# A change to a kernel

A Trainium2 kernel in raw Bass. Each change is traced through the code before it is run; then its result is given, and at the end why.

## The inputs

From the reference program:

~~~python
kernel_name = 'mk_vit_tower_cls_d1_tok_img1024_r4_9eadd8'
~~~

The reference program's inputs, by name, type and shape:

~~~text
x: float32 [8, 256, 256, 1]
cls_tok: float32 [1, 1, 256]
L0_tok_Wa: float32 [1024, 1]
L0_tok_ba: float32 [1]
L0_tok_Wd1: float32 [3072, 3]
L0_tok_bd1: float32 [3]
L0_tok_Wd2: float32 [12288, 3]
L0_tok_bd2: float32 [3]
L0_tok_Wd3: float32 [49152, 3]
L0_tok_bd3: float32 [3]
L0_attn_W_qkv: float32 [4, 256, 3072]
L0_attn_W_r: float32 [4, 256, 1024]
L0_attn_W_o: float32 [4, 1024, 256]
L0_attn_u: float32 [16, 64]
L0_attn_v: float32 [16, 64]
L0_attn_ln1_g: float32 [4, 256]
L0_attn_ln1_b: float32 [4, 256]
L0_attn_W_ff1: float32 [4, 256, 1024]
L0_attn_b_ff1: float32 [4, 1024]
L0_attn_W_ff2: float32 [4, 1024, 256]
L0_attn_b_ff2: float32 [4, 256]
L0_attn_ln2_g: float32 [4, 256]
L0_attn_ln2_b: float32 [4, 256]
L0_ffn_macro_w: float32 [256, 4]
L0_ffn_micro_w: float32 [4, 256, 2]
L0_ffn_gate_w: float32 [8, 256, 512]
L0_ffn_up_w: float32 [8, 256, 512]
L0_ffn_down_w: float32 [8, 512, 256]
~~~

## The kernel

This version passes the check below. Parts that the changes do not touch are left out, as marked.

~~~python
from contextlib import ExitStack
import numpy as np
import concourse.bass as bass
from concourse import mybir
F32 = mybir.dt.float32
F16 = mybir.dt.float16
I32 = mybir.dt.int32
ALU = mybir.AluOpType
ACT = mybir.ActivationFunctionType
AX = mybir.AxisListType
P = 128
B = 8
IMG = 256
D = IMG
KC = D // P
S = IMG + 1
CLS = IMG
L, H, DH, DF = 4, 16, 64, 1024
HD = H * DH
NP = HD // P
QT = 2
FC = DF // P
EPS = 1e-5
WS = 16.0
NT = B * QT + 1
E_N, E_F, E_G, E_K = 8, 512, 4, 2
# ... lines 27 to 33 stand in the diff
SPLIT = 256
G1, B1, G2, B2, BF2, BF1 = 0, 2, 4, 6, 8, 10
PAR_COLS = 18
BF1W = PAR_COLS
PAR_ALL = BF1W + FC
def class_row(h, copy):
    return 32 * (h // 4) + 4 * copy + h % 4
def const_arrays():
    pos = np.arange(S - 1, -1, -1, dtype=np.float32)
    freq = (np.float32(1.0) / np.power(np.float32(10000.0), np.arange(0, D, 2, dtype=np.float32) / np.float32(D))).astype(np.float32)
    ang = pos[:, None] * freq[None, :]
    r = np.concatenate([np.sin(ang), np.cos(ang)], axis=-1).astype(np.float32)
    r = np.concatenate([r[1:], r[:1]], axis=0)
    rT = np.ascontiguousarray(r.T.reshape(KC, P, S).transpose(1, 0, 2))
    p = np.arange(P)
    head = 2 * np.arange(NP)[None, :] + (p[:, None] >= DH)
    hmask = np.zeros((P, NP, 32), np.float32)
    for copy in range(3):
        for i in range(4):
            hmask[:, :, 4 * copy + i] = head % 4 == i
    sel = np.zeros((P, NP, P), np.float16)
    for c in range(NP):
        for m in range(P):
            for copy in range(2):
                sel[class_row(2 * c + (m >= DH), copy), c, m] = 1.0
    lo_row = (p[:, None] % 32 // 4 == 1).astype(np.float32)
# ... lines 60 to 66 stand in the diff
        sb = lambda n, s, d=F32: ctx.enter_context(nc.sbuf_tensor(n, s, d))
        used = []
        def sem(n):
            used.append(ctx.enter_context(nc.semaphore(n)))
            return used[-1]
        img = sb("img", [P, B, 8, 64])
        wd = [sb("wd_l1", [P, 384, 3]), sb("wd_l2", [P, 96, 3]), sb("wd_l3", [P, 24, 3])]
        wa = sb("wa", [P, 8])
        bias = sb("gate_bias", [P, 10])
        scale = sb("gate_scale", [P, 10])
# ... lines 77 to 87 left out
        xt = sb("xt", [P, NT, D])
# ... lines 89 to 93 left out
        hmask = sb("hmask", [P, NP, 32])
# ... lines 95 to 100 left out
        bank = [ctx.enter_context(nc.psum_tensor(f"ta{i}", [P, 512], F32)) for i in range(8)]
        ident, W, u16, wm, rT2, kr16, sel, res_w, par_all, par, cc = (keep[k] for k in (
            "ident", "w", "u16", "wm", "rT2", "kr16", "sel", "res_w", "par_all", "par", "cc"))
        img_in, wd_in, small_in = sem("img_in"), sem("wd_in"), sem("small_in")
        dve = sem("dve_step")
        const_ok, part_ok, tot_ok, logit_ok, exp_ok, rec_ok = map(sem, (
            "const_ok", "part_ok", "tot_ok", "logit_ok", "exp_ok", "rec_ok"))
        h0_out, h0_in, var_ok, ln_ok, y0_ok, xn_ok = map(sem, (
            "h0_out", "h0_in", "var_ok", "ln_ok", "y0_ok", "xn_ok"))
        tr_ok, hi_ok, lo_ok, hd_out = map(sem, ("tr_ok", "hi_ok", "lo_ok", "hd_out"))
        w_in = [sem(f"w_in{i}") for i in range(NS)]
        w_hi, w_scaled, w_lo, w_lo_v, w_centred = map(sem, ("w_hi", "w_scaled", "w_lo", "w_lo_v", "w_centred"))
        set_in, pool_step, kr_done, kr_ok, cc_done, cc_ok = map(sem, (
# ... lines 114 to 121 left out
        def _(sp):
# ... lines 123 to 127 left out
            sp.dma_start(ident[:, :], io["c_ident"]).then_inc(small_in, 16)
# ... lines 129 to 148 left out
        def _(pool):
            n = [0]
            def step(ins):
                ins.then_inc(pool_step, 1)
                n[0] += 1
                pool.wait_ge(pool_step, n[0])
            pool.memset(ones[:, :], 1.0).then_inc(const_ok, 1)
            for a, b_, v in ((0, 1, -0.125), (1, 4, 0.125), (4, 7, 0.25), (7, 10, 0.5)):
                pool.memset(scale[:, a:b_], v).then_inc(const_ok, 1)
# ... lines 158 to 168 left out
            for i in range(BY_POOL):
                t, c = wst[:, i % NS, :], slice(i * 2048, (i + 1) * 2048)
                pool.wait_ge(w_hi, i + 1)
                pool.tensor_tensor(W[:, 1, c], t, W[:, 0, c], ALU.subtract).then_inc(w_lo, 1)
        @block.scalar
        def _(act):
# ... lines 175 to 181 left out
            def weights_hi(i):
# ... lines 183 to 186 left out
                if i < BY_POOL:
                    act.activation(t, t, ACT.Copy, scale=WS).then_inc(w_scaled, 1)
                    act.wait_ge(w_scaled, i + 1)
                    act.activation(hi, t, ACT.Copy).then_inc(w_hi, 1)
                else:
                    act.activation(hi, t, ACT.Copy, scale=WS).then_inc(w_hi, 1)
# ... lines 193 to 203 left out
            for j in range(NP):
                act.wait_ge(kr_done, j + 1)
                act.activation(kr16[:, j, :], bank[4 + j % 2][:, 0:S], ACT.Copy).then_inc(kr_ok, 1)
            act.wait_ge(cc_done, 1)
            act.activation(cc[:, :], bank[2][:, 0:S], ACT.Copy).then_inc(cc_ok, 1)
# ... lines 209 to 213 left out
            act.activation(rstd[:, 1, :], rstd[:, 0, :], ACT.Exp, scale=-0.5).then_inc(y0_ok, 1)
            for b in range(B + 1):
# ... lines 216 to 220 left out
                act.activation(dst, src, ACT.Copy).then_inc(hi_ok, 1)
        @block.vector
        def _(v):
            n = [0]
            def step(ins, wait=True):
                ins.then_inc(dve, 1)
                n[0] += 1
                if wait:
                    v.wait_ge(dve, n[0])
            def centre_weights(i):
# ... lines 231 to 234 left out
                v.tensor_tensor(t, t, wmean[:, :].unsqueeze(2).broadcast_to([P, CJ, SPLIT]), ALU.add).then_inc(w_centred, 1)
            def split_weights(i):
# ... lines 237 to 240 left out
                v.scalar_tensor_tensor(W[:, 1, c], wst[:, i % NS, :], WS, W[:, 0, c],
                                       ALU.mult, ALU.subtract).then_inc(w_lo_v, 1)
# ... lines 243 to 275 left out
            v.tensor_tensor(z3, z3, top[:, :, :].unsqueeze(3).broadcast_to([P, B, 3, 3]), ALU.subtract).then_inc(logit_ok, 1)
# ... lines 277 to 320 left out
            for b in range(B + 1):
# ... lines 322 to 327 left out
                v.tensor_tensor(dst, src, hi, ALU.subtract).then_inc(lo_ok, 1)
# ... lines 329 to 362 left out
def load_tokens(sp, io, rows, done):
# ... lines 364 to 366 left out
    sp.dma_start(rows[0:B, NT - 1, :], io["h0c"]).then_inc(done, 16)
def layer_norm_rows(v, step, x, out, stats, mv, rstd, var_ok, y0_ok):
    rows = lambda t: P if t < NT - 1 else B
# ... lines 370 to 384 left out
class At:
    def __init__(self, eng, g):
        self.eng, self.g, self.kept = eng, g, {}
    def __call__(self, per, off):
        if isinstance(self.g, int):
            return per * self.g + off
        if per not in self.kept:
            self.kept[per] = self.eng.snap(self.g * per)
        return self.kept[per] + off if off else self.kept[per]
    def put(self, reg, per, off):
        value = self(per, off)
        if isinstance(value, int):
            return value
        self.eng.reg_mov(reg, value)
        return reg
    def prepare(self, *pers):
        for per in pers:
            self(per, 0)
VBD_COPY = H * HD + H * DH
# ... lines 404 to 406 left out
def vbd_diagonal(vbd, copy):
    first = copy * VBD_COPY
# ... lines 409 to 411 left out
        self.first, self.last, self.last_layer = first, last, last_layer
# ... lines 413 to 449 left out
def attention_stage(nc, io, keep):
    with ExitStack() as ctx:
        sb = lambda n, s, d=F32: ctx.enter_context(nc.sbuf_tensor(n, s, d))
        sem = lambda n: ctx.enter_context(nc.semaphore(n))
        W, ident, hcls, u16, wm, rT2, kr16, sel, res_w, par_all, par, cc = (keep[k] for k in (
# ... lines 455 to 476 left out
        lo_row = sb("lo_row", [P, 1])
        ecol = sb("ecol", [P, QT, P])
        pt = sb("pt", [P, H, 2, QT, S], F16)
        hid = pt[:, 0:4, :, :, :].rearrange("p h t k s -> p (h t k s)").rearrange("p (t f s) -> p t f s", t=2, f=FC)
# ... lines 481 to 494 left out
        bank = [ctx.enter_context(nc.psum_tensor(f"bk{i}", [P, 512], F32)) for i in range(8)]
        class_rows = lambda t: t.rearrange("p k (j w) -> p k j w", w=32)[:, :, :, 0:4].rearrange("p k j i -> p j i k")
        by_quad = lambda t: t.rearrange("p (j i) k -> p j i k", i=4)
        const_ok = sem("const_ok2")
        lo_row_in = sem("lo_row_in")
        zero_out, hin_in, hres_in, vbd_in, stack_in, hd_out, vbd_out, cc_out, cb_in = map(sem, (
            "zero_out", "hin_in", "hres_in", "vbd_in", "stack_in", "hd_out2", "vbd_out", "cc_out", "cb_in"))
        w_sem = {n: sem(n) for n in ("w_qk_in", "w_v_in", "w_r_in", "w_o_in", "w_1_in", "w_2_in")}
        vcls_done, kr_done, cc_done, proj_done, v_done = map(sem, ("vcls_done", "kr_done", "cc_done", "proj_done", "v_done"))
        cs_done, s_done, t_done, clst_done, key_done = map(sem, ("cs_done", "s_done", "t_done", "clst_done", "key_done"))
        rb_done, o_done, wo_done, var1_done, ff1_done, ff2_done, var2_done = map(sem, (
            "rb_done", "o_done", "wo_done", "var1_done", "ff1_done", "ff2_done", "var2_done"))
        vcls_hi, kr_ok, q_ok, v_hi, ecol_ok = map(sem, ("vcls_hi", "kr_ok", "q_ok", "v_hi", "ecol_ok"))
        e_ok, ec_ok, p_hi, pc_hi, key_hi, rb_ok, o_hi = map(sem, ("e_ok", "ec_ok", "p_hi", "pc_hi", "key_hi", "rb_ok", "o_hi"))
        sq1_ok, ln1_ok, y1_ok, z1_hi, relu_ok, ff1_hi = map(sem, ("sq1_ok", "ln1_ok", "y1_ok", "z1_hi", "relu_ok", "ff1_hi"))
        sq2_ok, ln2_ok, y2_ok, z2_hi = map(sem, ("sq2_ok", "ln2_ok", "y2_ok", "z2_hi"))
        cc_ok, vcls_lo, k_ok, v_lo = map(sem, ("cc_ok", "vcls_lo", "k_ok", "v_lo"))
        qbd_ok, sc_ok, s_ok, p_lo, pc_lo, rs_ok, key_lo, on_ok, o_lo = map(sem, (
# ... lines 513 to 524 left out
        TERMS = ((0, 0), (0, 1), (1, 0))
# ... lines 526 to 541 left out
        def _(sp):
# ... lines 543 to 548 left out
            count = sp.alloc_register("sp_count")
            def hold(signal, n):
                if not isinstance(n, int):
                    sp.reg_mov(count, n)
                    n = count
                sp.wait_ge(const_ok, CONST)
                sp.wait_ge(signal, n)
# ... lines 556 to 560 left out
            def stack(at, part):
# ... lines 562 to 565 left out
                for a in range(2):
                    rows = slice(64 * a, 64 * a + 64)
# ... lines 568 to 594 left out
            def body(at, l, b, kind):
                n0 = chunks_before(at, l, kind)
                at1 = At(sp, at.g + 1)
# ... lines 598 to 668 left out
        def _(pool):
            count, count2 = pool.alloc_register("pool_count"), pool.alloc_register("pool_count2")
# ... lines 671 to 741 left out
            def body(at, l, b, kind):
                at1 = At(pool, at.g + 1)
# ... lines 744 to 762 left out
        def _(pe):
            mm = pe.matmul
            count = pe.alloc_register("pe_count")
# ... lines 766 to 819 left out
            first = At(pe, 0)
# ... lines 821 to 827 left out
            def body(at, l, b, kind):
                at1 = At(pe, at.g + 1)
# ... lines 830 to 840 left out
                for h in range(H):
                    for qt in range(QT):
# ... lines 843 to 846 left out
                        mm(bank[qt][:, 0:S], q, kl[:, h, :], start=False, stop=True).then_inc(s_done, 1)
# ... lines 848 to 897 left out
                for c in range(NP):
# ... lines 899 to 905 left out
                    mm(bank[RB[c % 2]][:, 0:S], sel[:, c, :], pkr[:, 1, :], start=True, stop=True).then_inc(rb_done, 1)
                    mm(bank[OB[c % 3]][:, 0:S], vbd[:, c * P:(c + 1) * P], pkr[:, 0, :], start=False, stop=True).then_inc(o_done, 1)
# ... lines 908 to 933 left out
                for j in range(FC):
                    if kind.next and 1 <= j <= 2:
                        pe.wait_ge(v_lo, at1(4, j))
# ... lines 937 to 955 left out
        def _(act):
# ... lines 957 to 962 left out
            def v_part(at, u):
                act.wait_ge(v_done, at(4, u + 1))
                tt, half = divmod(u, 2)
                act.activation(vs[:, 0, tt, half * 512:half * 512 + 512], bank[VB[u]][:, :], ACT.Copy).then_inc(v_hi, 1)
            def class_v(atl):
                for half in range(2):
                    act.wait_ge(vcls_done, atl(2, half + 1))
                    act.activation(vcl[:, 0, half * 512:half * 512 + 512], bank[6 + half][0:B, :], ACT.Copy).then_inc(vcls_hi, 1)
            def first_rstd(var_done, n, bk, log_ok, y_ok):
                act.wait_ge(var_done, n)
                act.activation(y[:, :], bank[bk][:, 0:S], ACT.Ln, bias=eps[:, 0:1]).then_inc(log_ok, 1)
                act.wait_ge(log_ok, n)
                act.activation(y[:, :], y[:, :], ACT.Exp, scale=-0.5).then_inc(y_ok, 1)
            def ln2_hi(at):
                act.wait_ge(hd_out, at(16, -16))
                for k in range(KC):
                    act.wait_ge(z2_ok, at(2, k - 1))
                    act.activation(hout[:, 0, k, :], x[:, k, :], ACT.Copy).then_inc(z2_hi, 1)
# ... lines 981 to 989 left out
            first = At(act, 0)
# ... lines 991 to 998 left out
            def p_part(at, h):
                act.wait_ge(t_done, at(16, h + 1))
                act.activation(pt[:, h, 0, :, 0:IMG], bank[2 + h % 2][:, :].rearrange("p (k s) -> p k s", k=QT), ACT.Copy).then_inc(p_hi, 1)
            def o_part(at, c):
                act.wait_ge(on_ok, at(8, c + 1))
                act.activation(o2[:, 0, c, :], x[:, c % 2, :], ACT.Copy).then_inc(o_hi, 1)
            def body(at, l, b, kind):
                at1, atl, atl1 = At(act, at.g + 1), At(act, l), At(act, l + 1)
                act.wait_ge(sc_ok, at(1, 1))
                act.activation(ec[:, :], ec[:, :], ACT.Exp, bias=nbc[:, 0:1], scale=-1.0, accum_out=sumc[:, 0:1]).then_inc(ec_ok, 1)
                for h in range(H):
                    for qt in range(QT):
                        act.wait_ge(s_ok, at(32, 2 * h + qt + 1))
                        act.activation(E[:, h % 2, qt, :], E[:, h % 2, qt, :], ACT.Exp, bias=nb[:, 2 * h + qt:2 * h + qt + 1],
                                       scale=-1.0, accum_out=sums[:, qt, h:h + 1]).then_inc(e_ok, 1)
# ... lines 1014 to 1020 left out
                    if h == 2:
                        act.wait_ge(clst_done, at(1, 1))
                        act.activation(by_quad(pt[:, :, 0, :, CLS]), class_rows(bank[6][:, 0:QT * P].rearrange("p (k w) -> p k w", k=QT)), ACT.Copy).then_inc(pc_hi, 1)
# ... lines 1024 to 1030 left out
                    act.activation(ecol[:, :, class_row(h, 0):class_row(h, 3):4], E[:, h % 2, :, CLS:S].broadcast_to([P, QT, 3]), ACT.Copy).then_inc(ecol_ok, 1)
# ... lines 1032 to 1035 left out
                act.activation(pkh[:, :, 0:IMG], bank[6][:, :].rearrange("p (t s) -> p t s", t=2), ACT.Copy).then_inc(key_hi, 1)
                act.activation(pkh[:, :, CLS:S], ecr[:, :, :], ACT.Copy).then_inc(key_hi, 1)
                for c in range(NP):
# ... lines 1039 to 1041 left out
                    act.activation(sq[:, c % 2, :], bank[RB[c % 2]][:, 0:S], ACT.Copy, scale=1.0 / WS).then_inc(rb_ok, 1)
# ... lines 1043 to 1045 left out
                for m in range(KC):
                    act.wait_ge(wo_done, at(2, m + 1))
                    act.activation(sq[:, m, :], bank[4 + m][:, 0:S], ACT.Square, scale=1.0 / WS).then_inc(sq1_ok, 1)
# ... lines 1049 to 1056 left out
                if kind.next:
                    act.wait_ge(proj_lo, at1(16, 16))
                for j in range(FC):
                    act.wait_ge(ff1_done, at(8, j + 1))
                    if j % 2:
                        act.wait_ge(ff1_lo, at(8, j - 1))
                        act.activation(rel[:, 1, :], bank[FB[j % 3]][:, 0:S], ACT.Relu, bias=par[:, BF1 + j:BF1 + j + 1], scale=1.0 / WS).then_inc(relu_ok, 1)
                    act.activation(hid[:, 0, j, :], bank[FB[j % 3]][:, 0:S], ACT.Relu, bias=par[:, BF1 + j:BF1 + j + 1], scale=1.0 / WS).then_inc(ff1_hi, 1)
# ... lines 1065 to 1067 left out
                for m in range(KC):
                    act.wait_ge(ff2_done, at(2, m + 1))
                    act.activation(sq[:, m, :], bank[4 + m][:, 0:S], ACT.Square, bias=par[:, BF2 + m:BF2 + m + 1], scale=1.0 / WS).then_inc(sq2_ok, 1)
# ... lines 1071 to 1074 left out
        def _(v):
            count = v.alloc_register("dve_count")
# ... lines 1077 to 1081 left out
            def v_part(at, u):
# ... lines 1083 to 1085 left out
                v.tensor_tensor(vs[:, 1, tt, c], bank[VB[u]][:, :], vs[:, 0, tt, c], ALU.subtract).then_inc(v_lo, 1)
            def class_v(atl):
                for half in range(2):
                    v.wait_ge(vcls_hi, atl(2, half + 1))
                    c = slice(half * 512, half * 512 + 512)
                    v.tensor_tensor(vcl[:, 1, c], bank[6 + half][0:B, :], vcl[:, 0, c], ALU.subtract).then_inc(vcls_lo, 1)
            def class_q(at):
                v.wait_ge(proj_lo, at(16, 16))
                for a in range(2):
                    rows = slice(DH * a, DH * a + DH)
                    for of in range(2):
                        i = 2 * of + a
                        v.tensor_copy(qbd[rows, :, of::2, i:i + 12:4],
                                      rq[rows, :, of::2, CLS:S].broadcast_to([DH, 2, 4, 3])).then_inc(qbd_ok, 1)
# ... lines 1100 to 1108 left out
            def variance_y(y_ok, n, bk, done):
                v.wait_ge(y_ok, n)
                v.scalar_tensor_tensor(t1[:, :], bank[bk][:, 0:S], EPS, y[:, :], ALU.add, ALU.mult).then_inc(done, 1)
            v.wait_ge(lo_row_in, 16)
            first = At(v, 0)
# ... lines 1114 to 1119 left out
            def p_part(at, h):
                v.wait_ge(p_hi, at(16, h + 1))
                v.tensor_tensor(pt[:, h, 1, :, 0:IMG], bank[2 + h % 2][:, :].rearrange("p (k s) -> p k s", k=QT),
                                pt[:, h, 0, :, 0:IMG], ALU.subtract).then_inc(p_lo, 1)
            def inverse_sums(j):
                out = rs[:, :, 32 * j:32 * j + 8].rearrange("p q (k i) -> p q k i", i=4)
                v.reciprocal(out, sums[:, :, 4 * j:4 * j + 4].unsqueeze(2).broadcast_to([P, QT, 2, 4])).then_inc(rs_ok, 1)
            def o_part(at, c):
                v.wait_ge(o_hi, at(8, c + 1))
                v.tensor_tensor(o2[:, 1, c, :], x[:, c % 2, :], o2[:, 0, c, :], ALU.subtract).then_inc(o_lo, 1)
            def chunk_mean(at, l, kind, c, k):
# ... lines 1131 to 1135 left out
                v.tensor_scalar(row_mean[:, i:i + 1], row_mean[:, i:i + 1], -WS / SPLIT, None, ALU.mult).then_inc(mean_ok, 1)
            def body(at, l, b, kind):
                at1, atl, atl1 = At(v, at.g + 1), At(v, l), At(v, l + 1)
# ... lines 1139 to 1144 left out
                for h in range(H):
                    if h >= 2:
                        v.wait_ge(t_done, at(16, h - 1))
# ... lines 1148 to 1163 left out
                    if h == 3:
                        v.wait_ge(pc_hi, at(1, 1))
                        v.tensor_tensor(by_quad(pt[:, :, 1, :, CLS]), class_rows(bank[6][:, 0:QT * P].rearrange("p (k w) -> p k w", k=QT)),
                                        by_quad(pt[:, :, 0, :, CLS]), ALU.subtract).then_inc(pc_lo, 1)
# ... lines 1168 to 1186 left out
                v.scalar_tensor_tensor(pkr[:, :, CLS:S], pkh[:, :, CLS:S], lo_row[:, 0:1], ecr[:, :, :], ALU.mult, ALU.add).then_inc(key_lo, 1)
# ... lines 1188 to 1206 left out
                for m in range(KC):
# ... lines 1208 to 1210 left out
                    v.tensor_scalar(x[:, m, :], bank[4 + m][:, 0:S], 1.0 / WS, None, ALU.mult).then_inc(x1_ok, 1)
# ... lines 1212 to 1222 left out
                for k in range(KC):
                    v.wait_ge(z1_hi, at(2, k + 1))
                    v.scalar_tensor_tensor(hmid[:, 1, k, :], x[:, k, :], par[:, B1 + k:B1 + k + 1], hmid[:, 0, k, :],
                                           ALU.add, ALU.subtract).then_inc(z1_lo, 1)
# ... lines 1227 to 1231 left out
                def hidden_lo(j):
                    v.wait_ge(ff1_hi, at(8, j + 1))
                    if j % 2:
                        v.wait_ge(relu_ok, at(4, j // 2 + 1))
                        v.tensor_tensor(hid[:, 1, j, :], rel[:, 1, :], hid[:, 0, j, :], ALU.subtract).then_inc(ff1_lo, 1)
                    else:
                        v.wait_ge(rel_ok, at(4, j // 2 + 1))
                        v.scalar_tensor_tensor(hid[:, 1, j, :], rel[:, 0, :], 1.0 / WS, hid[:, 0, j, :],
                                               ALU.mult, ALU.subtract).then_inc(ff1_lo, 1)
# ... lines 1241 to 1253 left out
                for m in range(KC):
# ... lines 1255 to 1257 left out
                    v.tensor_scalar(x[:, m, :], bank[4 + m][:, 0:S], 1.0 / WS, par[:, BF2 + m:BF2 + m + 1], ALU.mult, ALU.add).then_inc(x2_ok, 1)
            iterations(v, body)
            variance_y(y2_ok, L * B, 7, vy_ok)
def expert_stage(nc, io, keep):
    with ExitStack() as ctx:
        sb = lambda n, s, d=F32: ctx.enter_context(nc.sbuf_tensor(n, s, d))
        sem = lambda n: ctx.enter_context(nc.semaphore(n))
        ident = keep["ident"]
        ident_h = sb("ident_h", [P, P], F16)
        upper = sb("upper", [P, P])
        upper_h = sb("upper_h", [P, P], F16)
        ones_h = sb("ones_h", [P, P], F16)
# ... lines 1270 to 1278 stand in the diff
        rstd = sb("rstd2", [P, 3, NT])
        rw = sb("rw", [P, KC, E_G + E_N])
        rw2 = sb("rw2", [P, 2, KC, E_G + E_N], F16)
        s_ = sb("route_s", [P, NT, E_G + E_N])
        top = sb("route_top", [P, NT, 1])
        val = sb("route_val", [P, NT, 1])
        eq = sb("route_eq", [P, NT, E_G])
        eq_h = sb("route_eq_h", [P, NT, E_G], F16)
        rem = sb("route_rem", [P, NT, 1])
        pair_sum = sb("route_pair", [P, NT, E_G])
        share = sb("route_share", [P, NT, E_G, E_K])
        total = sb("slot_total", [P, NT, E_G])
        upto = sb("slot_upto", [P, 2, NT, E_G])
        cmp = sb("slot_cmp", [P, E_G, SLOT_TILES])
        tiles_n = sb("slot_tiles", [P, E_G])
        end = sb("slot_end", [P, E_G])
        base = sb("slot_base", [P, E_G])
        place = sb("slot_place", [P, NT, E_G])
        slot_f = sb("slot_f", [P, NT])
        slot = sb("slot", [P, NT], I32)
        group_f = sb("group_f", [P, SLOT_TILES])
# ... lines 1300 to 1306 stand in the diff
        hf = sb("hidden_f", [P, E_K, E_F])
# ... lines 1308 to 1327 stand in the diff
        block = ctx.enter_context(nc.Block())
        def images(b):
# ... lines 1330 to 1398 stand in the diff
            act.wait_ge(var_ok, 1)
            act.activation(rstd[:, 0, :], rstd[:, 2, :], ACT.Ln).then_inc(ln_ok, 1)
            act.wait_ge(ln_ok, 1)
            act.activation(rstd[:, 1, :], rstd[:, 0, :], ACT.Exp, scale=-0.5).then_inc(y0_ok, 1)
            for b in range(B + 1):
                act.wait_ge(tr_done, b + 1)
                src, dst = images(b)
                act.activation(dst(0), src, ACT.Copy).then_inc(xt_hi, 1)
            act.wait_ge(route_done, 1)
            act.wait_ge(zero_ok, ZEROS)
            n = E_G + E_N
# ... lines 1410 to 1437 stand in the diff
            def step(ins, wait=True):
                ins.then_inc(dve, 1)
                n[0] += 1
# ... lines 1441 to 1451 stand in the diff
                if b < B:
                    r = y[:, QT * b:QT * b + QT, :]
                    src = bank[b][:, :].rearrange("p (j d) -> p j d", j=QT)
                else:
                    r, src = y[0:B, NT - 1, :], bank[0][0:B, 0:D]
                v.tensor_tensor(r, src, r, ALU.add).then_inc(h1_ok, 1)
            v.wait_ge(h1_ok, B + 1)
            v.wait_ge(zero_ok, ZEROS)
            layer_norm_rows(v, step, y, xn[:, :, 0:D], stats, mv, rstd, var_ok, y0_ok)
            v.sem_inc(xn_ok, 1)
            for b in range(B + 1):
                v.wait_ge(xt_hi, b + 1)
                src, dst = images(b)
                v.tensor_tensor(dst(1), src, dst(0), ALU.subtract).then_inc(xt_lo, 1)
# ... lines 1466 to 1498 left out
            step(v.tensor_tensor(place[:, :, :], place[:, :, :], base[:, :].unsqueeze(1).broadcast_to([P, NT, E_G]), ALU.add))
            step(v.tensor_tensor(place[:, :, :], place[:, :, :], eq[:, :, :], ALU.mult))
            step(v.tensor_reduce(slot_f[:, :], place[:, :, :], AX.X, ALU.add))
            step(v.tensor_copy(slot[:, :], slot_f[:, :]))
            step(v.tensor_tensor(cmp[:, 0:E_G - 1, :], steps[:, NT:].unsqueeze(1).broadcast_to([P, E_G - 1, SLOT_TILES]),
                                 end[:, 0:E_G - 1].unsqueeze(2).broadcast_to([P, E_G - 1, SLOT_TILES]), ALU.is_ge))
            step(v.tensor_reduce(group_f[:, :], cmp[:, 0:E_G - 1, :].rearrange("p g j -> p j g"), AX.X, ALU.add))
            step(v.tensor_copy(group[:, :], group_f[:, :]))
            v.sem_inc(slot_ok, 1)
            step(v.tensor_scalar(val[:, :, :], top[:, :, :], 1e-9, None, ALU.add))
            step(v.reciprocal(val[:, :, :], val[:, :, :]))
            step(v.tensor_tensor(val[:, :, :], val[:, :, :], top[:, :, :], ALU.mult))
            step(v.tensor_tensor(eq[:, :, :], eq[:, :, :], val[:, :, :].broadcast_to([P, NT, E_G]), ALU.mult))
            step(v.tensor_reduce(pair_sum[:, :, :], m, AX.X, ALU.add))
            step(v.tensor_scalar(pair_sum[:, :, :], pair_sum[:, :, :], 1e-9, None, ALU.add))
            step(v.reciprocal(pair_sum[:, :, :], pair_sum[:, :, :]))
# ... lines 1515 to 1558 stand in the diff
            pe.wait_ge(identh_ok, 1)
            pe.wait_ge(ha_in, 16)
            for b in range(B + 1):
                if b == B:
                    pe.wait_ge(h1_ok, 1)
                for j in range(QT if b < B else 1):
                    for k in range(KC):
                        for t in range(2):
                            lhs = ha[:, b, t, k, j * P:(j + 1) * P] if b < B else ha[:, :, t, k, CLS]
                            out = bank[b % B][0:P if b < B else B, j * D + k * P:j * D + (k + 1) * P]
                            r = mm(out, lhs, ident_h[:, :], start=t == 0, stop=t == 1)
                r.then_inc(res_done, 1)
            pe.wait_ge(xn_ok, 1)
            for b in range(B):
                for k in range(KC):
                    for j in range(QT):
                        r = pe.transpose(bank[b][:, (k * QT + j) * P:(k * QT + j + 1) * P], xn[:, QT * b + j, k * P:(k + 1) * P], ident[:, :])
                r.then_inc(tr_done, 1)
            pe.wait_ge(xt_lo, 1)
            for k in range(KC):
                r = pe.transpose(bank[0][:, k * B:(k + 1) * B], xn[0:B, NT - 1, k * P:(k + 1) * P], ident[0:B, 0:B])
            r.then_inc(tr_done, 1)
            pe.wait_ge(xt_lo, B + 1)
            n = E_G + E_N
            for t in range(NT):
                for i, (k, a, m) in enumerate((k, a, m) for k in range(KC) for a in range(2) for m in range(2)):
                    r = mm(bank[1][0:rows(t), t * n:(t + 1) * n], xT[:, m, k, cols(t)], rw2[:, a, k, :], start=i == 0, stop=i == 7)
            r.then_inc(route_done, 1)
            pe.wait_ge(zero_ok, ZEROS)
            pe.wait_ge(eq_ok, 1)
# ... lines 1589 to 1652 stand in the diff
        def _(pool):
            for s in semaphores:
                pool.sem_clear(s)
def vit_tower(nc, io):
    half = lambda n, s: nc.dram_tensor(n, s, F16, kind="Internal").ap()
    io["hd"] = half("hd_dram", [B, P, 2 * KC * S])
    io["w_split"] = half("w_split_dram", [L, P, 2, W_COLS])
# ... lines 1660 to 1666 stand in the diff
    with ExitStack() as ctx:
        sb = lambda n, s, d=F32: ctx.enter_context(nc.sbuf_tensor(n, s, d))
        keep = {"ident": sb("ident", [P, P])}
        with ExitStack() as inner:
            keep["w"] = inner.enter_context(nc.sbuf_tensor("w_sb", [P, 2, W_COLS], F16))
            held = lambda n, s, d=F32: keep.update({n: inner.enter_context(nc.sbuf_tensor(n, s, d))})
# ... lines 1673 to 1678 left out
            held("sel", [P, NP, P], F16)
# ... lines 1680 to 1714 left out
    io = {n[3:-5]: nc.dram_tensor(n, a.shape, mybir.dt.from_np(a.dtype), kind="ExternalInput").ap() for n, a in arrays.items()}
# ... lines 1716 to 1718 left out
~~~

## The check

Each version is built for the chip and then run in the instruction-level simulator with its race detector on. The run must end, and the outputs must be finite and agree with the reference within bounds. A version can fail by a data race, a semaphore race, a deadlock, NaN or inf, wrong values, a read of memory that it has not written, or a refusal by the build. The simulator fills memory that was never written with NaN and refuses most reads of bytes that still belong to an earlier tile.

## Change 1, to the kernel above

~~~diff
--- before.py
+++ after.py
@@ -27,7 +27,10 @@
 EFC = E_F // P
 TOKENS = B * S
 SLOT_TILES = (TOKENS + E_G * (P - 1)) // P
-ROW = D + E_K
+UNITS = SLOT_TILES * E_K
+HOME, REST = D + E_K, D + E_K + 2
+ROW = REST + D
+XB = 4
 C_QKV, C_R, C_1, C_O, C_2 = 0, 6144, 8192, 10240, 12288
 W_COLS = 14336
 E_COLS = 3072
@@ -60,7 +63,11 @@
     upper = (p[:, None] < p[None, :]).astype(np.float32)
     steps = np.concatenate([P * np.arange(NT), np.arange(SLOT_TILES)]).astype(np.float32)
     row_on = (p[:, None] < B).astype(np.float32)
-    return {"c_lo_row": -lo_row, "c_upper": upper, "c_steps": steps, "c_row_on": row_on, "c_rT": rT, "c_hmask": hmask, "c_sel": sel, "c_ident": np.eye(P, dtype=np.float32)}
+    home = np.zeros((P, NT), np.float32)
+    for t in range(NT - 1):
+        home[:, t] = t // QT * S + 1 + t % QT * P + p
+    home[:, NT - 1] = p * S
+    return {"c_lo_row": -lo_row, "c_upper": upper, "c_steps": steps, "c_row_on": row_on, "c_home": home, "c_rT": rT, "c_hmask": hmask, "c_sel": sel, "c_ident": np.eye(P, dtype=np.float32)}
 def token_stage(nc, io, keep):
     NS = 3
     with ExitStack() as ctx:
@@ -1270,9 +1277,9 @@
         steps = sb("steps", [P, NT + SLOT_TILES])
         row_on = sb("row_on", [P, 1])
         ha = sb("ha", [P, B, 2, KC, S], F16)
-        y = sb("y_rows", [P, NT, D])
         xn = sb("xn_rows", [P, NT, ROW])
-        back = xn
+        y = xn[:, :, REST:ROW]
+        homes = sb("homes", [P, NT])
         xT = sb("xT_cols", [P, 2, KC, TOKENS], F16)
         stats = sb("stats2", [P, NT, 6])
         mv = sb("mv2", [P, NT, 2])
@@ -1300,7 +1307,8 @@
         group = sb("group", [P, SLOT_TILES], I32)
         zero = sb("zero_row", [P, ROW])
         we = sb("we_sb", [P, E_N, E_CHUNKS, 2, SPLIT], F16)
-        xs = sb("xs", [P, 2, ROW])
+        xs = sb("xs", [P, XB, ROW])
+        home = sb("home", [P, 2, 1], I32)
         xt = sb("xt_slots", [P, 2, 2, KC, P], F16)
         ys = sb("ys", [P, 2, D])
         gs = sb("gate_silu", [P, E_K, E_F])
@@ -1308,20 +1316,20 @@
         hid = sb("hidden", [P, E_K, 2, E_F], F16)
         bank = [ctx.enter_context(nc.psum_tensor(f"ex{i}", [P, 512], F32)) for i in range(8)]
         ha_in, h0_in, rw_in, we_in, zeros_in = map(sem, ("ha_in", "h0_in3", "rw_in", "we_in", "zeros_in"))
-        scattered, out_done = map(sem, ("scattered", "out_done"))
-        gathered = [sem(f"gathered{i}") for i in range(B + 1)]
-        xs_in, ys_out = [sem("xs_in0"), sem("xs_in1")], [sem("ys_out0"), sem("ys_out1")]
+        scattered = sem("scattered")
+        out_done = [sem("out_done0"), sem("out_done1")]
+        xs_in = [sem(f"xs_in{i}") for i in range(XB)]
         zero_ok, identh_ok, res_done, h1_ok, var_ok, y0_ok, ln_ok, xn_ok = map(sem, (
             "zero_ok", "identh_ok", "res_done", "h1_ok", "var_ok3", "y0_ok3", "ln_ok3", "xn_ok3"))
         tr_done, xt_hi, xt_lo, route_done, rexp_ok, dve = map(sem, (
             "tr_done", "xt_hi", "xt_lo", "route_done", "rexp_ok", "dve_step3"))
         eq_ok, rank_done, slot_ok, weights_ok = map(sem, ("eq_ok", "rank_done", "slot_ok", "weights_ok"))
-        x_done, x_hi, x_lo, down_done, y_ok, added = map(sem, ("x_done", "x_hi", "x_lo", "down_done", "y_ok", "added"))
-        per_expert = lambda n: [sem(f"{n}{k}") for k in range(E_K)]
-        gu_done, silu_ok, h_ok, t_done, hid_hi, hid_lo = map(per_expert, ("gu_done", "silu_ok", "h_ok", "ht_done", "hid_hi", "hid_lo"))
+        x_done, x_hi, x_lo, gu_done, silu_ok, h_ok, hid_hi, hid_lo, down_done = map(sem, (
+            "x_done", "x_hi", "x_lo", "gu_done", "silu_ok", "h_ok", "hid_hi", "hid_lo", "down_done"))
+        place_ok, y_half, y_ok, home_ok, zeros_set = map(sem, ("place_ok", "y_half", "y_ok", "home_ok", "zeros_set"))
         TERMS = ((0, 0), (0, 1), (1, 0))
         GATE, UP, DOWN = 0, 1024 // SPLIT, 2048 // SPLIT
-        ZEROS = 4
+        ZEROS = 5
         FCH = E_F // SPLIT
         cols = lambda t: slice(t * P, (t + 1) * P) if t < NT - 1 else slice(B * IMG, TOKENS)
         rows = lambda t: P if t < NT - 1 else B
@@ -1330,69 +1338,51 @@
             if b < B:
                 return bank[b][:, :].rearrange("p (k s) -> p k s", k=KC), (lambda t: xT[:, t, :, b * IMG:(b + 1) * IMG])
             return bank[0][:, 0:KC * B].rearrange("p (k b) -> p k b", k=KC), (lambda t: xT[:, t, :, B * IMG:TOKENS])
-        def slot_tiles(eng, tile):
-            with eng.Fori(0, SLOT_TILES // 2 - 1) as i:
-                for parity in range(2):
-                    tile(At(eng, eng.snap(i * 2 + parity)), parity, False)
-            for parity in range(2):
-                tile(At(eng, SLOT_TILES - 2 + parity), parity, parity == 1)
         @block.sync
         def _(sp):
-            count = sp.alloc_register("sp_count3")
             sp.dma_start(ha[:, :, :, :, :].rearrange("p b t k s -> p b (t k s)"), io["hd"].rearrange("b p n -> p b n")).then_inc(ha_in, 16)
             load_tokens(sp, io, y, h0_in)
             sp.dma_start(rw[:, :, :], io["rw"]).then_inc(rw_in, 16)
             sp.dma_start(upper[:, :], io["c_upper"]).then_inc(rw_in, 16)
             sp.dma_start(steps[:, :], io["c_steps"].partition_broadcast(P)).then_inc(rw_in, 16)
             sp.dma_start(row_on[:, :], io["c_row_on"]).then_inc(rw_in, 16)
+            sp.dma_start(homes[:, :], io["c_home"]).then_inc(rw_in, 16)
             sp.wait_ge(zero_ok, ZEROS)
             sp.dma_start(io["xs"].rearrange("(j p) c -> p j c", p=P), zero[:, :].unsqueeze(1).broadcast_to([P, SLOT_TILES, ROW])).then_inc(zeros_in, 16)
             for e in range(E_N):
                 sp.dma_start(we[:, e, :, :, :].rearrange("p j t c -> p j (t c)"),
                              io["we_split"][e * E_CHUNKS:(e + 1) * E_CHUNKS].rearrange("j p t c -> p j (t c)")).then_inc(we_in, 16)
-            def hold(signal, n):
-                if not isinstance(n, int):
-                    sp.reg_mov(count, n)
-                    n = count
-                sp.wait_ge(zero_ok, ZEROS)
-                sp.wait_ge(signal, n)
-            def load(j, parity):
-                sp.dma_start(xs[:, parity, :], io["xs"][bass.ds(j * P, P), :]).then_inc(xs_in[parity], 16)
-            def tile(at, parity, last):
-                if not isinstance(at.g, int):
-                    hold(x_done, at(1, 1))
-                    hold(h_ok[1], at(1, 1))
-                    load(at(1, 2), parity)
-                hold(y_ok, at(1, 1))
-                sp.dma_start(io["ys"][bass.ds(at(P, 0), P), :], ys[:, parity, :]).then_inc(ys_out[parity], 16)
+            def load(j):
+                sp.dma_start(xs[:, j % XB, :], io["xs"][j * P:(j + 1) * P, :]).then_inc(xs_in[j % XB], 16)
             sp.wait_ge(scattered, 16 * NT)
-            for j in range(2):
-                load(j, j)
-            slot_tiles(sp, tile)
-            for b in range(B):
-                sp.wait_ge(added, QT * (b + 1))
-                sp.dma_start(io["out"][b, 1:S, :].rearrange("(j p) d -> p j d", p=P), y[:, QT * b:QT * b + QT, :]).then_inc(out_done, 16)
-            sp.wait_ge(added, NT)
-            sp.dma_start(io["out"][:, 0, :], y[0:B, NT - 1, :]).then_inc(out_done, 16)
-            sp.wait_ge(out_done, 16 * (B + 1))
+            for j in range(SLOT_TILES):
+                if j >= XB:
+                    sp.wait_ge(y_ok, j - XB + 1)
+                load(j)
+            for i in range(2):
+                sp.wait_ge(out_done[i], 16 * SLOT_TILES // 2)
         @block.gpsimd
         def _(pool):
             pool.memset(mv[:, :, :], 1.0).then_inc(zero_ok, 1)
             pool.memset(s_[:, :, :], 0.0).then_inc(zero_ok, 1)
-            pool.memset(zero[:, :], 0.0).then_inc(zero_ok, 1)
+            pool.memset(zero[:, :], 0.0).then_inc(zeros_set, 1)
+            pool.wait_ge(zeros_set, 1)
+            pool.memset(zero[:, HOME:HOME + 1], float(2 * TOKENS)).then_inc(zero_ok, 1)
+            pool.memset(xn[:, :, HOME + 1:REST], 0.0).then_inc(zero_ok, 1)
             pool.memset(ones_h[:, :], 1.0).then_inc(zero_ok, 1)
             pool.wait_ge(zeros_in, 16)
+            pool.wait_ge(zero_ok, ZEROS)
+            pool.wait_ge(home_ok, 1)
             pool.wait_ge(slot_ok, 1)
             pool.wait_ge(weights_ok, 1)
             for t in range(NT):
                 r = rows(t)
                 pool.indirect_dma_start(io["xs"], bass.IndirectOffsetOnAxis(slot[0:r, t:t + 1], 0), xn[0:r, t, :], None).then_inc(scattered, 16)
-            pool.wait_ge(scattered, 16 * NT)
-            for i in range(2):
-                pool.wait_ge(ys_out[i], 16 * SLOT_TILES // 2)
-            for t in range(NT):
-                r = rows(t)
-                pool.indirect_dma_start(back[0:r, t, 0:D], None, io["ys"], bass.IndirectOffsetOnAxis(slot[0:r, t:t + 1], 0)).then_inc(gathered[t // QT], 16)
+            for j in range(SLOT_TILES):
+                pool.wait_ge(place_ok, j + 1)
+                pool.wait_ge(y_ok, j + 1)
+                pool.indirect_dma_start(io["out"].rearrange("b s d -> (b s) d"), bass.IndirectOffsetOnAxis(home[:, j % 2, :], 0),
+                                        ys[:, j % 2, :], None, bounds_check=TOKENS - 1, oob_is_err=False).then_inc(out_done[j % 2], 16)
         @block.scalar
         def _(act):
             nc.scalar.preload_act_table_set("natural_log_exp_and_others")
@@ -1410,28 +1400,21 @@
             act.activation(s_[:, 0:NT - 1, :], bank[1][:, 0:(NT - 1) * n].rearrange("p (t n) -> p t n", n=n), ACT.Exp, scale=-1.0 / WS).then_inc(rexp_ok, 1)
             act.activation(s_[0:B, NT - 1, :], bank[1][0:B, (NT - 1) * n:NT * n], ACT.Exp, scale=-1.0 / WS).then_inc(rexp_ok, 1)
             nc.scalar.preload_act_table(ACT.Silu)
-            def rows_hi(at, parity):
-                act.wait_ge(x_done, at(1, 1))
-                act.activation(xt[:, parity, 0, :, :].rearrange("p k s -> p (k s)"), bank[7][:, 0:D], ACT.Copy).then_inc(x_hi, 1)
-            def silu(at, k):
-                act.wait_ge(gu_done[k], at(1, 1))
-                act.wait_ge(h_ok[k], at(1, 0))
-                act.activation(gs[:, k, :], bank[2 * k][:, :], ACT.Silu, scale=1.0 / WS).then_inc(silu_ok[k], 1)
-            def hidden_hi(at, k):
-                act.wait_ge(t_done[k], at(1, 1))
-                act.activation(hid[:, k, 0, :], bank[4 + k][:, :], ACT.Copy).then_inc(hid_hi[k], 1)
-            def tile(at, parity, last):
-                silu(at, 1)
-                hidden_hi(at, 0)
-                if not last:
-                    silu(At(act, at.g + 1), 0)
-                hidden_hi(at, 1)
-                if not isinstance(at.g, int):
-                    rows_hi(At(act, at.g + 2), parity)
-            for j in range(2):
-                rows_hi(At(act, j), j)
-            silu(At(act, 0), 0)
-            slot_tiles(act, tile)
+            def rows_hi(j):
+                act.wait_ge(x_done, j + 1)
+                act.activation(xt[:, j % 2, 0, :, :].rearrange("p k s -> p (k s)"), bank[7][:, j % 2 * D:j % 2 * D + D], ACT.Copy).then_inc(x_hi, 1)
+            rows_hi(0)
+            for u in range(UNITS):
+                act.wait_ge(gu_done, u + 1)
+                if u >= 2:
+                    act.wait_ge(h_ok, u - 1)
+                act.activation(gs[:, u % 2, :], bank[2 * (u % 3)][:, :], ACT.Silu, scale=1.0 / WS).then_inc(silu_ok, 1)
+                act.wait_ge(h_ok, u + 1)
+                if u >= 2:
+                    act.wait_ge(down_done, u - 1)
+                act.activation(hid[:, u % 2, 0, :], hf[:, u % 2, :], ACT.Copy).then_inc(hid_hi, 1)
+                if u % 2 == 0 and u // 2 + 1 < SLOT_TILES:
+                    rows_hi(u // 2 + 1)
         @block.vector
         def _(v):
             n = [0]
@@ -1441,11 +1424,12 @@
                 if wait:
                     v.wait_ge(dve, n[0])
             v.tensor_copy(ident_h[:, :], ident[:, :]).then_inc(identh_ok, 1)
-            v.wait_ge(rw_in, 16 * 4)
+            v.wait_ge(rw_in, 16 * 5)
             step(v.tensor_scalar(rw[:, :, :], rw[:, :, :], WS, None, ALU.mult))
             step(v.tensor_copy(rw2[:, 0, :, :], rw[:, :, :]))
             step(v.tensor_tensor(rw2[:, 1, :, :], rw[:, :, :], rw2[:, 0, :, :], ALU.subtract))
             step(v.tensor_copy(upper_h[:, :], upper[:, :]))
+            v.tensor_copy(xn[:, :, HOME], homes[:, :]).then_inc(home_ok, 1)
             v.wait_ge(h0_in, 16 * 5)
             for b in range(B + 1):
                 v.wait_ge(res_done, b + 1)
@@ -1515,44 +1499,35 @@
             step(v.tensor_tensor(eq[:, :, :], eq[:, :, :], pair_sum[:, :, :], ALU.mult))
             for i in range(E_K):
                 step(v.tensor_tensor(share[:, :, :, i], m[:, :, :, i], eq[:, :, :], ALU.mult))
+            step(v.tensor_scalar(share[:, :, :, :], share[:, :, :, :], 1.0 / (WS * WS), None, ALU.mult))
             for i in range(E_K):
                 step(v.tensor_reduce(xn[:, :, D + i], share[:, :, :, i], AX.X, ALU.add))
             v.sem_inc(weights_ok, 1)
-            def rows_lo(at, parity):
-                v.wait_ge(x_hi, at(1, 1))
-                v.tensor_tensor(xt[:, parity, 1, :, :].rearrange("p k s -> p (k s)"), bank[7][:, 0:D],
-                                xt[:, parity, 0, :, :].rearrange("p k s -> p (k s)"), ALU.subtract).then_inc(x_lo, 1)
-            def hidden(at, parity, k):
-                v.wait_ge(silu_ok[k], at(1, 1))
-                v.wait_ge(t_done[k], at(1, 0))
-                v.scalar_tensor_tensor(hf[:, k, :], bank[2 * k + 1][:, :], xs[:, parity, D + k:D + k + 1], gs[:, k, :],
-                                       ALU.mult, ALU.mult).then_inc(h_ok[k], 1)
-            def hidden_lo(at, k):
-                v.wait_ge(hid_hi[k], at(1, 1))
-                v.tensor_tensor(hid[:, k, 1, :], bank[4 + k][:, :], hid[:, k, 0, :], ALU.subtract).then_inc(hid_lo[k], 1)
-            def tile(at, parity, last):
-                hidden(at, parity, 1)
-                hidden_lo(at, 0)
-                if not last:
-                    hidden(At(v, at.g + 1), 1 - parity, 0)
-                hidden_lo(at, 1)
-                if not isinstance(at.g, int):
-                    rows_lo(At(v, at.g + 2), parity)
-                if isinstance(at.g, int):
-                    stored = 16 * (at.g // 2)
-                else:
-                    stored = at(8, -8 * parity)
-                v.wait_ge(ys_out[parity], stored)
-                v.wait_ge(down_done, at(1, 1))
-                v.tensor_scalar(ys[:, parity, :], bank[6][:, 0:D], 1.0 / (WS * WS), None, ALU.mult).then_inc(y_ok, 1)
-            for j in range(2):
-                rows_lo(At(v, j), j)
-            hidden(At(v, 0), 0, 0)
-            slot_tiles(v, tile)
-            for t in range(NT):
-                r = rows(t)
-                v.wait_ge(gathered[t // QT], 16 * (QT if t < NT - 1 else 1))
-                v.tensor_tensor(y[0:r, t, :], y[0:r, t, :], back[0:r, t, 0:D], ALU.add).then_inc(added, 1)
+            def rows_lo(j):
+                v.wait_ge(x_hi, j + 1)
+                v.tensor_tensor(xt[:, j % 2, 1, :, :].rearrange("p k s -> p (k s)"), bank[7][:, j % 2 * D:j % 2 * D + D],
+                                xt[:, j % 2, 0, :, :].rearrange("p k s -> p (k s)"), ALU.subtract).then_inc(x_lo, 1)
+            def finish(j):
+                if j >= 2:
+                    v.wait_ge(out_done[j % 2], 16 * (j // 2))
+                v.tensor_copy(home[:, j % 2, :], xs[:, j % XB, HOME:HOME + 1]).then_inc(place_ok, 1)
+                v.wait_ge(down_done, 2 * j + 2)
+                v.scalar_tensor_tensor(ys[:, j % 2, :], bank[6][:, 0:D], xs[:, j % XB, D:D + 1], xs[:, j % XB, REST:ROW],
+                                       ALU.mult, ALU.add).then_inc(y_half, 1)
+                v.wait_ge(y_half, j + 1)
+                v.scalar_tensor_tensor(ys[:, j % 2, :], bank[6][:, D:2 * D], xs[:, j % XB, D + 1:D + 2], ys[:, j % 2, :],
+                                       ALU.mult, ALU.add).then_inc(y_ok, 1)
+            rows_lo(0)
+            for u in range(UNITS):
+                v.wait_ge(silu_ok, u + 1)
+                v.tensor_tensor(hf[:, u % 2, :], bank[2 * (u % 3) + 1][:, :], gs[:, u % 2, :], ALU.mult).then_inc(h_ok, 1)
+                v.wait_ge(hid_hi, u + 1)
+                v.tensor_tensor(hid[:, u % 2, 1, :], hf[:, u % 2, :], hid[:, u % 2, 0, :], ALU.subtract).then_inc(hid_lo, 1)
+                if u % 2 == 0 and u // 2 + 1 < SLOT_TILES:
+                    rows_lo(u // 2 + 1)
+                if u % 2 and u >= 3:
+                    finish((u - 3) // 2)
+            finish(SLOT_TILES - 1)
         @block.tensor
         def _(pe):
             mm = pe.matmul
@@ -1589,64 +1564,54 @@
             flat = eq_h[:, :, :].rearrange("p t g -> p (t g)")
             mm(bank[2][:, 0:NT * E_G], upper_h[:, :], flat, start=True, stop=True)
             mm(bank[3][:, 0:NT * E_G], ones_h[:, :], flat, start=True, stop=True).then_inc(rank_done, 1)
-            of_tile = [pe.alloc_register("group_even"), pe.alloc_register("group_odd")]
-            def chosen(j):
-                return pe.value_load(group[0:1, bass.ds(j, 1)] if not isinstance(j, int) else group[0:1, j:j + 1], min_val=0, max_val=E_G - 1)
-            def transpose_rows(at, parity, loads):
-                pe.wait_ge(xs_in[parity], loads)
-                pe.wait_ge(x_lo, at(1, 0))
+            of_tile = [pe.alloc_register(f"group_of{i}") for i in range(3)]
+            def choose(j):
+                pe.reg_mov(of_tile[j % 3], pe.value_load(group[0:1, j:j + 1], min_val=0, max_val=E_G - 1))
+            def expert(u):
+                return pe.snap(of_tile[u // 2 % 3], min_val=0, max_val=E_G - 1) * E_K + u % 2
+            def transpose_rows(j):
+                pe.wait_ge(xs_in[j % XB], 16 * (j // XB + 1))
+                if j >= 2:
+                    pe.wait_ge(x_lo, j - 1)
                 for k in range(KC):
-                    r = pe.transpose(bank[7][:, k * P:(k + 1) * P], xs[:, parity, k * P:(k + 1) * P], ident[:, :])
+                    r = pe.transpose(bank[7][:, j % 2 * D + k * P:j % 2 * D + (k + 1) * P], xs[:, j % XB, k * P:(k + 1) * P], ident[:, :])
                 r.then_inc(x_done, 1)
-            def gate_up(at, parity, k, g):
-                if k == 0:
-                    pe.wait_ge(x_lo, at(1, 1))
-                pe.wait_ge(h_ok[k], at(1, 0))
-                for first, bk in ((GATE, 2 * k), (UP, 2 * k + 1)):
-                    for i, (q, (a, m)) in enumerate((q, t) for q in range(KC) for t in TERMS):
-                        w = we[:, bass.ds(g * E_K + k, 1), first + q * FCH:first + (q + 1) * FCH, a, :]
-                        r = mm(bank[bk][:, :], xt[:, parity, m, q, :], w.rearrange("p e j c -> p (e j) c"), start=i == 0, stop=i == 5)
-                r.then_inc(gu_done[k], 1)
-            def transpose_hidden(at, k):
-                pe.wait_ge(h_ok[k], at(1, 1))
-                pe.wait_ge(hid_lo[k], at(1, 0))
-                for f in range(EFC):
-                    r = pe.transpose(bank[4 + k][:, f * P:(f + 1) * P], hf[:, k, f * P:(f + 1) * P], ident[:, :])
-                r.then_inc(t_done[k], 1)
-            def down(at, k, g):
-                pe.wait_ge(hid_lo[k], at(1, 1))
-                if k == 0:
-                    pe.wait_ge(y_ok, at(1, 0))
+            def gate_up(u):
+                j = u // 2
+                if u % 2 == 0:
+                    pe.wait_ge(x_lo, j + 1)
+                if u >= 3:
+                    pe.wait_ge(h_ok, u - 2)
+                e = expert(u)
+                for first, bk in ((GATE, 2 * (u % 3)), (UP, 2 * (u % 3) + 1)):
+                    for f in range(EFC):
+                        for i, (q, (a, m)) in enumerate((q, t) for q in range(KC) for t in TERMS):
+                            w = we[:, bass.ds(e, 1), first + q * FCH + f // 2, a, f % 2 * P:f % 2 * P + P]
+                            r = mm(bank[bk][:, f * P:(f + 1) * P], w.rearrange("p e c -> p (e c)"), xt[:, j % 2, m, q, :], start=i == 0, stop=i == 5)
+                r.then_inc(gu_done, 1)
+            def down(u):
+                j, k = divmod(u, 2)
+                pe.wait_ge(hid_lo, u + 1)
+                if k == 0 and j:
+                    pe.wait_ge(y_ok, j)
+                e = expert(u)
                 for i, (f, (a, m)) in enumerate((f, t) for f in range(EFC) for t in TERMS):
-                    w = we[:, bass.ds(g * E_K + k, 1), DOWN + f, a, :].rearrange("p e c -> p (e c)")
-                    r = mm(bank[6][:, 0:D], hid[:, k, m, f * P:(f + 1) * P], w, start=k + i == 0, stop=(k == E_K - 1 and i == EFC * 3 - 1))
-                if k == E_K - 1:
-                    r.then_inc(down_done, 1)
-            def tile(at, parity, last):
-                g = pe.snap(of_tile[parity], min_val=0, max_val=E_G - 1)
-                ahead = not isinstance(at.g, int)
-                gate_up(at, parity, 1, g)
-                transpose_hidden(at, 0)
-                if not last:
-                    at1 = At(pe, at.g + 1)
-                    gate_up(at1, 1 - parity, 0, pe.snap(of_tile[1 - parity], min_val=0, max_val=E_G - 1))
-                if ahead:
-                    at2 = At(pe, at.g + 2)
-                    g2 = chosen(at(1, 2))
-                transpose_hidden(at, 1)
-                down(at, 0, g)
-                if ahead:
-                    transpose_rows(at2, parity, at(8, 32 - 8 * parity))
-                down(at, 1, g)
-                if ahead:
-                    pe.reg_mov(of_tile[parity], g2)
+                    w = we[:, bass.ds(e, 1), DOWN + f, a, :].rearrange("p e c -> p (e c)")
+                    r = mm(bank[6][:, k * D:(k + 1) * D], hid[:, u % 2, m, f * P:(f + 1) * P], w, start=i == 0, stop=i == EFC * 3 - 1)
+                r.then_inc(down_done, 1)
             pe.wait_ge(we_in, 16 * E_N)
             pe.wait_ge(slot_ok, 1)
-            for j in range(2):
-                transpose_rows(At(pe, j), j, 16)
-                pe.reg_mov(of_tile[j], chosen(j))
-            gate_up(At(pe, 0), 0, 0, pe.snap(of_tile[0], min_val=0, max_val=E_G - 1))
-            slot_tiles(pe, tile)
+            choose(0)
+            transpose_rows(0)
+            for u in range(UNITS):
+                gate_up(u)
+                if u >= 2:
+                    down(u - 2)
+                if u % 2 == 0 and u // 2 + 1 < SLOT_TILES:
+                    choose(u // 2 + 1)
+                    transpose_rows(u // 2 + 1)
+            for u in range(UNITS - 2, UNITS):
+                down(u)
 def clear(nc, semaphores):
     with nc.Block() as block:
         @block.gpsimd
@@ -1660,7 +1625,6 @@
     io["we_split"] = half("we_split_dram", [E_N * E_CHUNKS, P, 2, SPLIT])
     io["cc"] = nc.dram_tensor("cc_dram", [H * S], F32, kind="Internal").ap()
     io["xs"] = nc.dram_tensor("xs_dram", [SLOT_TILES * P, ROW], F32, kind="Internal").ap()
-    io["ys"] = nc.dram_tensor("ys_dram", [SLOT_TILES * P, D], F32, kind="Internal").ap()
     io["vbd"] = half("vbd_dram", [B, VBD_IMAGE])
     io["h0"] = nc.dram_tensor("h0_dram", [4, B, IMG * 64], F32, kind="Internal").ap()
     io["h0c"] = nc.dram_tensor("h0_cls_dram", [B, D], F32, kind="Internal").ap()
~~~

### Trace

1. The hunks in order.
- Constants: UNITS, HOME=258, REST=260, ROW=516, XB=4.
- `c_home` [128,17] is added.
- `y` becomes columns 260:516 of `xn`; `homes` is new; `back` goes.
- `xs` gets 4 slots; `home` [P,2,1] int32 is new.
- Semaphores: `out_done` becomes a list, `xs_in` grows from two to XB, counters go per unit, and ZEROS goes from 4 to 5.
- SP: static loads, with output stores removed.
- Pool: extra memsets, then a scatter into `out` for each slot tile.
- ACT, DVE and PE: the loops unroll over 40 units. Gate/up swaps its operands, the hidden transposes go, bank 6 splits into halves by expert, and bank 7 into halves by tile parity.
- `share` is scaled, and the `ys` DRAM tensor goes.

2. Sizes. TOKENS=2056 and SLOT_TILES=2564//128=20, so UNITS=40 and NT=17. SBUF growth: `xn` 35088 against 17544+17408 is +136, `homes` +68, `zero` +1032, `xs` 8256−2064=+6192, `home` +8, about 7.4 KB. The large tensors are `we` 98304 (12 chunks), `ha` and `xT` 16448 each, `xn` 35088, `xs` 8256, `zero` 2064, `xt` and `ys` 4096, and `gs`+`hf`+`hid` 12288, which sum to 192992. Identity-like tiles add 1792 and the small ones about 5 KB. Near 200 KB against about 208 KiB usable, so it fits.

3. Who writes each column of a scattered row? Columns 0:256 come from layer norm and 256/257 from `tensor_reduce(xn[:, :, D + i]...)`. Column 258 comes from `tensor_copy(xn[:, :, HOME], homes)` after `rw_in` 80, which is exactly five DMAs. Column 259 comes from the Pool memset and 260:516 from the token loads plus `h1_ok`. Pool waits `zero_ok` 5, `home_ok`, `slot_ok` and `weights_ok`, and each DVE write is waited for on DVE before `weights_ok`. Tile 16 scatters only rows 0:8, the rows that `load_tokens` fills. The interior of `load_tokens` is left out; its printed line slices `rows` with plain indices.

4. `zero_ok` count: mv, s_, the HOME column of `zero`, the pad, and ones_h make 5. The full memset of `zero` signals `zeros_set` and is waited for before column 258 is overwritten with 4112.0. SP waits for 5 before broadcasting. This closes.

5. Home values. t=0, p=0 gives 1. t=3, p=5 gives 257+1+128+5=391, which is image 1, position 134, as the old `(j p)` store had it. t=15, p=127 gives 7·257+1+128+127=2055. Class rows are p·257. All 2056 rows are named once. Padding slots carry 4112, above `bounds_check=TOKENS - 1` = 2055, and `oob_is_err=False` drops them. No row is named by two DMAs, so unordered scatters j and j+1 touch different bytes.

6. Gate/up arithmetic. The stationary operand is `we[..., first + q*FCH + f//2, a, f%2*P...]`. With FCH=2 and 256-wide chunks, f=3 reads chunk 1, columns 128:256, which are hidden features 384:512. The output is `w.T @ xt`: features on partitions, tokens in columns f·128. That is the layout `hid[:, u%2, m, f*P:...]` needs as the stationary operand of `down`, so no transpose is missing. (a, m) still pair weight part with activation part.

7. Written bits. Each of the four f groups in a bank finishes all six matmuls before the next `start` clears the bank's bits. The Trainium skill's PSUM page says bits, not data, are cleared, so finished columns survive. In bank 6 the k=0 half finishes before k=1 starts. Closed.

8. Scaling. The up branch carries 16 and the down weights 16; `share` times 1/256 undoes both. `ys` = first half·w0 + residual, then second half·w1 + `ys`, with `y_half` waited for between. Each instruction has one PSUM tensor input. Zero rows give zero, which is finite.

9. Banks 0 to 5. `gate_up(3)` waits `h_ok` 1, so unit 0's DVE read is done, and its ACT read preceded that through `silu_ok`. `gate_up(39)` waits 37, unit 36. First uses: bank 0 was released by `xt_lo` 9, while banks 1 to 3 sit behind `eq_ok`/`slot_ok`; the DVE lines between are left out.

10. Bank 7: does `transpose_rows(j)` write it while half j−1 is still read? Its own wait, `x_lo >= j-1`, covers only tile j−2. However PE first ran `gate_up(2(j-1))`, which waits `x_lo` j. For j=1 that is `x_lo` 1, and for j=19 it is 19. So both readers of tile j−1 have finished and no collision arises.

11. Bank 6: `down(2j)` waits `y_ok` j, meaning `finish(j-1)` has read both halves; `finish(j)` waits `down_done` 2j+2. For j=19 that is 40, the total. Closed.

12. SBUF reuse.
- `gs`: ACT waits `h_ok` u−1.
- `hid`: ACT waits `down_done` u−1, and DVE follows `hid_hi`.
- `hf`: DVE has passed `hid_hi` for u−2. DVE's read of its own `hf` is ordered by ACT's `wait_ge(h_ok, u + 1)` and then `hid_hi`.
- `xt`: `rows_hi(j)` runs after `gu_done` 2j−1, covering tile j−2's units 2j−4 and 2j−3.
- `xs` slot: `load(4)` waits `y_ok` 1, after the last read in `finish(0)`; the PE read precedes it through `x_hi`. The earlier `home` copy on DVE is also before it, since the Trainium skill's TensorE page calls the DVE queue strict FIFO; moreover `y_half` is waited for in between.

13. `home` and `ys` slots: `finish(2)` waits `out_done[0]` 16, i.e. DMA 0 complete. `finish(19)` waits `out_done[1]` 144, nine DMAs (1 to 17). DMA j is issued only after `y_ok` j+1, so one DMA is in flight per semaphore and partial increments cannot be mixed, as the DMA page of the Trainium skill requires. SP ends on 160 each, ten DMAs. `xs_in[j%4]` likewise has one load in flight.

14. Deadlock. At u=3 PE runs gate_up(3), then down(1). ACT's `hid_hi` for unit 3 needs `down_done` 2, met by down(1). DVE then reaches `finish(0)`. PE at u=4 needs `x_lo` 3, from rows_lo(2) at DVE u=2, which needs transpose_rows(2) at PE u=2 and load(2), free. down(2) needs `y_ok` 1, from finish(0). At u=6 transpose_rows(4) needs load(4), behind `y_ok` 1. At the end, u=39 calls finish(18) with `down_done` 38 from down(37); down(38) needs `y_ok` 19; finish(19) closes. Nothing cycles.

15. Expert registers. `choose(j+3)` overwrites slot j%3 at u=2j+4, after down(2j+1) at u=2j+3. Group is at most 3, so e is at most 7. The register-addressed operand is now stationary rather than moving. Many snaps are unrolled on PE, and register supply is the builder's matter that no printed line settles.

16. Weighing. No race, count error, layout error or cycle was found. The riskiest new access is bank 7's other half in `transpose_rows(j)`, closed by `pe.wait_ge(x_lo, j + 1)` in the preceding `gate_up`. Remaining doubt lies with the builder: the register-addressed stationary operand, unrolled register use and the bounded scatter. A pass is forecast.

Verdict before the run: it passes the check (chance of passing: 79 in 100).

### Result

The version passed the check. It also gave the right result on a Trainium2 chip.

## Why change 1 passed

A near version produced NaN or inf:

~~~text
NonfiniteError: xs_dram has 31232 nan elements, 47.286821705426355%
~~~

From that version to this one:

~~~diff
--- before.py
+++ after.py
@@ -1306,5 +1306,5 @@
         group_f = sb("group_f", [P, SLOT_TILES])
         group = sb("group", [P, SLOT_TILES], I32)
-        zero = sb("zero_row", [P, REST])
+        zero = sb("zero_row", [P, ROW])
         we = sb("we_sb", [P, E_N, E_CHUNKS, 2, SPLIT], F16)
         xs = sb("xs", [P, XB, ROW])
@@ -1327,8 +1327,8 @@
         x_done, x_hi, x_lo, gu_done, silu_ok, h_ok, hid_hi, hid_lo, down_done = map(sem, (
             "x_done", "x_hi", "x_lo", "gu_done", "silu_ok", "h_ok", "hid_hi", "hid_lo", "down_done"))
-        place_ok, y_half, y_ok, home_ok = map(sem, ("place_ok", "y_half", "y_ok", "home_ok"))
+        place_ok, y_half, y_ok, home_ok, zeros_set = map(sem, ("place_ok", "y_half", "y_ok", "home_ok", "zeros_set"))
         TERMS = ((0, 0), (0, 1), (1, 0))
         GATE, UP, DOWN = 0, 1024 // SPLIT, 2048 // SPLIT
-        ZEROS = 6
+        ZEROS = 5
         FCH = E_F // SPLIT
         cols = lambda t: slice(t * P, (t + 1) * P) if t < NT - 1 else slice(B * IMG, TOKENS)
@@ -1349,5 +1349,5 @@
             sp.dma_start(homes[:, :], io["c_home"]).then_inc(rw_in, 16)
             sp.wait_ge(zero_ok, ZEROS)
-            sp.dma_start(io["xs"].rearrange("(j p) c -> p j c", p=P)[:, :, 0:REST], zero[:, :].unsqueeze(1).broadcast_to([P, SLOT_TILES, REST])).then_inc(zeros_in, 16)
+            sp.dma_start(io["xs"].rearrange("(j p) c -> p j c", p=P), zero[:, :].unsqueeze(1).broadcast_to([P, SLOT_TILES, ROW])).then_inc(zeros_in, 16)
             for e in range(E_N):
                 sp.dma_start(we[:, e, :, :, :].rearrange("p j t c -> p j (t c)"),
@@ -1366,6 +1366,7 @@
             pool.memset(mv[:, :, :], 1.0).then_inc(zero_ok, 1)
             pool.memset(s_[:, :, :], 0.0).then_inc(zero_ok, 1)
-            pool.memset(zero[:, 0:HOME], 0.0).then_inc(zero_ok, 1)
-            pool.memset(zero[:, HOME:REST], float(2 * TOKENS)).then_inc(zero_ok, 1)
+            pool.memset(zero[:, :], 0.0).then_inc(zeros_set, 1)
+            pool.wait_ge(zeros_set, 1)
+            pool.memset(zero[:, HOME:HOME + 1], float(2 * TOKENS)).then_inc(zero_ok, 1)
             pool.memset(xn[:, :, HOME + 1:REST], 0.0).then_inc(zero_ok, 1)
             pool.memset(ones_h[:, :], 1.0).then_inc(zero_ok, 1)
~~~

The place most easily broken is the padding rows of `xs_dram`. Rows are now 516 wide, and `load(j)` reads all 516 columns of 128 rows, but the Pool scatter fills only rows that hold tokens. Every other row must get its bytes from the zero fill. The passing version has `zero = sb("zero_row", [P, ROW])`, clears all of it, waits `zeros_set` before putting 4112.0 in column `HOME`, and broadcasts all `ROW` columns. `pool.wait_ge(zeros_in, 16)` puts the fill before the scatter.

The near version filled and sent only `0:REST`, columns 0 to 259. Columns 260 to 515 of padding rows stayed unwritten. The message fits: 31232 = 122 × 256, and 31232 of 128 × 516 = 66048 is 47.2868 percent. That is likely one slot-tile load with 6 token rows and 122 padding rows; the message names only `xs_dram`.

The rule is the stated check: memory never written holds NaN. The reads of `REST:ROW` stay in their own partition, and padding rows go to 4112, past `bounds_check=TOKENS - 1`. So the near version would likely leave `out` right on a chip; not run.

The trace in hindsight. The forecast was right. One sentence is too broad: step 15 says the register-addressed operand is now stationary, which holds for `gate_up` only, since in `down` the operand `w` is still the moving one. Steps 4 and 8 decided the padding rows, but thinly: step 4 has the full memset and the broadcast, step 8 says "Zero rows give zero". Neither checks that the fill covers columns 260 to 515, nor quotes `pool.wait_ge(zeros_in, 16)`, and step 16 names bank 7 as the riskiest access instead. Steps 3 and 9 rest partly on left-out lines (`load_tokens`, the routing part of DVE), and the small-tile sum in step 2 is an estimate. The pass settles the builder doubts of steps 15 and 16: the register-addressed stationary operand, the unrolled snaps and the bounded scatter are accepted.

To carry over. When a change widens the rows of a DRAM buffer that is pre-filled and then partly overwritten by a scatter, check that the fill covers every new column of the rows the scatter skips, since later loads read whole rows.
